# A change to a kernel

A Trainium2 kernel in raw Bass. Each change is traced through the code before it is run; then its result is given, and at the end why.

## The inputs

From the reference program:

~~~python
kernel_name = 'mk_decoder_postln_d2_seqx_r4_0d7c41'
~~~

The reference program's inputs, by name, type and shape:

~~~text
x: float32 [4, 512, 256]
ctx_1024: float32 [4, 1601, 256]
mask_BxS2_bk0: bool [4, 1601]
L0_attn_Wqkv: float32 [256, 768]
L0_attn_bqkv: float32 [768]
L0_attn_Wout: float32 [256, 256]
L0_attn_bout: float32 [256]
L0_attn_omega: float32 [2, 16, 16, 32]
L0_attn_quad_nodes: float32 [2]
L0_attn_quad_weights: float32 [2]
L0_xattn_W: float32 [256, 512]
L0_xattn_b: float32 [256]
L0_ffn_Wr: float32 [256, 8]
L0_ffn_br: float32 [8]
L0_ffn_ln_g: float32 [256]
L0_ffn_ln_b: float32 [256]
L0_ffn_W1: float32 [8, 256, 1024]
L0_ffn_b1: float32 [8, 1024]
L0_ffn_W2: float32 [8, 1024, 256]
L0_ffn_b2: float32 [8, 256]
L1_attn_in_proj_weight: float32 [3072, 256]
L1_attn_in_proj_bias: float32 [3072]
L1_attn_out_proj_weight: float32 [256, 1024]
L1_attn_out_proj_bias: float32 [256]
L1_xattn_kv_gate: float32 []
L1_xattn_gamma_media: float32 [256]
L1_xattn_beta_media: float32 [256]
L1_xattn_gamma_lat: float32 [256]
L1_xattn_beta_lat: float32 [256]
L1_xattn_Wq: float32 [256, 512]
L1_xattn_Wk: float32 [256, 512]
L1_xattn_Wv: float32 [256, 512]
L1_xattn_Wout: float32 [512, 256]
L1_ffn_gate_w: float32 [256, 8]
L1_ffn_w1: float32 [8, 256, 1024]
L1_ffn_b1: float32 [8, 1024]
L1_ffn_w2: float32 [8, 1024, 256]
L1_ffn_b2: float32 [8, 256]
~~~

## The kernel

This version passes the check below. Parts that the changes do not touch are left out, as marked.

~~~python
from contextlib import ExitStack
import numpy as np
import concourse.bass as bass
from concourse import mybir
F32 = mybir.dt.float32
F32R = mybir.dt.float32r
I32 = mybir.dt.int32
U32 = mybir.dt.uint32
U8 = mybir.dt.uint8
BF16 = mybir.dt.bfloat16
ALU = mybir.AluOpType
ACT = mybir.ActivationFunctionType
AX_X = mybir.AxisListType.X
P = 128
B, S, D = 4, 512, 256
KD = D // P
J = S // P
T = B * J
# ... lines 19 to 26 left out
def layer0_attention(nc, sc, g):
    ctx = ExitStack()
    numbers = g["a_sems"] = []
    with ctx:
        def sb(name, shape, dt=F32):
            return ctx.enter_context(nc.sbuf_tensor("a_" + name, shape, dt))
        def sem(name):
            s = ctx.enter_context(nc.semaphore("a_" + name))
            numbers.append(s.num)
# ... lines 36 to 115 left out
        def uses(g_, place):
            b, s = g_ // J + 1, g_ % J
            made = []
            if s == 0 and place == 0 and 0 < b <= B:
                made += [("R", b - 1, n) for n in (2, 3)]
            if b < B:
                t = b * J
                if s == 0 and (place < 3 or b == 0):
                    made += [("qk", t + place), ("v", t + place)]
                elif s == 1:
                    made += {0: [("T", t), ("T", t + 1)], 1: [("qk", t + 3), ("v", t + 3)] if b else [], 3: [("T", t + 2), ("T", t + 3)]}.get(place, [])
                elif s >= 2:
                    n = 2 * PLACES * (s - 2) + 2 * place
                    made += [("f", b) + f for f in FEATURES[n:n + 2]]
                if s == 3 and place == 3:
                    made += [("R", b, n) for n in (0, 1)]
            return made
# ... lines 133 to 139 left out
        for g_ in STEPS:
            for place in range(PLACES):
                for use in uses(g_, place):
                    USE[use] = len(BY_NUMBER)
                    BY_NUMBER.append(use)
# ... lines 145 to 694 left out
def experts(nc, top, g, layer):
    C = layer + 1
# ... lines 697 to 700 left out
    with ctx:
        def sb(name, shape, dt=F32):
            return ctx.enter_context(nc.sbuf_tensor("f%d_%s" % (layer, name), shape, dt))
        def sem(name):
            return ctx.enter_context(nc.semaphore("f%d_%s" % (layer, name)))
# ... lines 706 to 716 left out
        def load_expert(eng, e):
            if e >= 1:
                eng.wait_ge(w_loaded, 32 * e)
            eng.dma_start(w1[:, e * KD * F:(e + 1) * KD * F], g["L%d_ffn_w1" % layer][e]).then_inc(w_loaded, 16)
            eng.dma_start(w2[:, e * KF * D:(e + 1) * KF * D], g["L%d_ffn_w2" % layer][e]).then_inc(w_loaded, 16)
# ... lines 722 to 745 left out
def dispatch(nc, g, layer, source, target, tile_expert, gates, gather, load_expert, b1, b2, lncols, b_loaded):
    C = layer + 1
    N = T * C
    NT = tiles_of(C)
    PARTS = 4
    NP = N // PARTS
    COUNTS, RANKS, PLACED = 0, 1, 2
    PS, LG, ones = g["PS"], g["LG"], g["ones"]
    ctx = ExitStack()
    with ctx:
        def sb(name, shape, dt=F32):
            return ctx.enter_context(nc.sbuf_tensor("d%d_%s" % (layer, name), shape, dt))
        def sem(name):
            s = ctx.enter_context(nc.semaphore("d%d_%s" % (layer, name)))
            g["e_sems"][layer].append(s.num)
            return s
        before = sb("before", [P, P], BF16)
# ... lines 763 to 770 left out
        number = sb("number", [P, N])
        limits = sb("limits", [P, T])
        less = sb("less", [P, E])
        again = sb("again", [P, E, N + 1])
# ... lines 775 to 779 left out
        oh = sb("oh", [P, (N + 1) * E], BF16)
        ex = sb("ex", [P, T, E])
        gd = sb("gd", [P, T])
        cum = sb("cum", [P, E, N + 1])
# ... lines 784 to 786 left out
        base = sb("base", [P, E, N])
        at = sb("at", [P, E, N])
        slotf = sb("slotf", [P, N])
        slot = sb("slot", [P, N], I32)
        tile_of = sb("tile_of", [P, N], I32)
        place_of = sb("place_of", [P, N], I32)
        in_tile = sb("in_tile", [P, N, NT], BF16)
        here = sb("here", [P, N, P], BF16)
        names = sb("names", [P, N, 2, NT], BF16)
# ... lines 796 to 800 left out
        oh_ready, counted, ranked = sem("oh_ready"), sem("counted"), sem("ranked")
# ... lines 802 to 808 left out
        def _(sp):
# ... lines 810 to 821 left out
            sp.dma_start(b1[:], g["L%d_ffn_b1" % layer]).then_inc(b_loaded, 16)
            sp.dma_start(b2[:], g["L%d_ffn_b2" % layer]).then_inc(b_loaded, 16)
        @block.gpsimd
        def _(pool):
# ... lines 826 to 842 left out
            nc.gpsimd.iota(spare_i[:], [[P, NT]], base=(N + 1) * P, channel_multiplier=1).then_inc(more_consts, 1)
            nc.gpsimd.iota(token_i[:], [[1, 1]], base=0, channel_multiplier=1).then_inc(more_consts, 1)
            nc.gpsimd.tensor_scalar(number[:], iotaf[:, 0:N], 1.0, None, ALU.add).then_inc(more_consts, 1)
# ... lines 846 to 863 left out
        def _(dve):
# ... lines 865 to 890 left out
            dve.wait_ge(counted, 1)
            flat = lambda a: a[:].rearrange("p e n -> p (e n)")
            link(nc.vector.tensor_tensor_scan(flat(cum), flat(again), PS[:, COUNTS, 0:(N + 1) * E], 0.0, ALU.mult, ALU.add))
            link(nc.vector.tensor_tensor(more[:], cum[:, :, N:N + 1].to_broadcast([P, E, T]),
# ... lines 895 to 897 left out
            link(nc.vector.scalar_tensor_tensor(base[:], tend[:, 0:E, None].to_broadcast([P, E, N]), float(P), cum[:, :, 0:N],
                                                ALU.mult, ALU.add))
            dve.wait_ge(ranked, 1)
            link(nc.vector.tensor_tensor(at[:], PS[:, RANKS, 0:N * E].rearrange("p (e n) -> p e n", e=E), base[:], ALU.add))
# ... lines 902 to 907 left out
            nc.vector.tensor_tensor(in_tile[:], tile_of[:, :, None].to_broadcast([P, N, NT]),
                                    iota[:, None, 0:NT].to_broadcast([P, N, NT]), ALU.is_equal).then_inc(in_tile_ready, 1)
            for q in range(PARTS):
# ... lines 911 to 913 left out
                if q == 0:
                    dve.wait_ge(in_tile_ready, 1)
                    nc.vector.tensor_tensor(names[:, :, 0, :], in_tile[:], number[:, :, None].to_broadcast([P, N, NT]), ALU.mult)\
# ... lines 917 to 938 left out
        def _(pe):
            pe.wait_ge(consts, 5)
            pe.wait_ge(oh_ready, 1)
            nc.tensor.matmul(PS[:, COUNTS, 0:(N + 1) * E], all_ones[:], by_expert, start=True, stop=True).then_inc(counted, 1)
            nc.tensor.matmul(PS[:, RANKS, 0:N * E], before[:], by_expert[:, :, 1:], start=True, stop=True).then_inc(ranked, 1)
            pe.wait_ge(tokens_named, 1)
            pe.wait_ge(tiles_named, 1)
            for q in range(PARTS):
                pe.wait_ge(here_ready, q + 1)
                for m in range(q * NP, (q + 1) * NP):
                    mm = nc.tensor.matmul(PS[:, PLACED, 0:2 * NT], here[:, m, :],
                                          names[:, m].rearrange("p i j -> p (i j)"), start=(m == 0), stop=(m == N - 1))
            mm.then_inc(all_placed, 1)
def multiply(nc, g, layer, w1, w2, b1, b2, lncols, target, tile_expert, xin, xin_loaded, gather, load_expert,
             w_loaded, b_loaded, load_results):
    C = layer + 1
# ... lines 955 to 962 left out
    with ctx:
        def sb(name, shape, dt=F32):
            return ctx.enter_context(nc.sbuf_tensor("m%d_%s" % (layer, name), shape, dt))
        def sem(name):
            s = ctx.enter_context(nc.semaphore("m%d_%s" % (layer, name)))
            g["e_sems"][layer].append(s.num)
# ... lines 969 to 1112 left out
def collect(nc, g, layer, gates, room, yg, loaded, GROUP, load_results):
    C = layer + 1
# ... lines 1115 to 1117 left out
    with ctx:
        def sb(name, shape, dt=F32):
            return ctx.enter_context(nc.sbuf_tensor("c%d_%s" % (layer, name), shape, dt))
        def sem(name):
            s = ctx.enter_context(nc.semaphore("c%d_%s" % (layer, name)))
            g["e_sems"][layer].append(s.num)
# ... lines 1124 to 1216 left out
    at = (-(-g["S2"] // P) - half // D) * D
# ... lines 1218 to 1229 left out
def layer1_attention(nc, top, g):
    ctx = ExitStack()
    with ctx:
        def sb(name, shape, dt=F32):
            return ctx.enter_context(nc.sbuf_tensor("l1_" + name, shape, dt))
        def sem(name):
            return ctx.enter_context(nc.semaphore("l1_" + name))
# ... lines 1237 to 1265 left out
        CT = -(-S2 // P)
# ... lines 1267 to 1377 left out
        def _(act):
# ... lines 1379 to 1422 left out
            def weigh_to(grp, made, end):
                for part in range(made, end):
                    weigh(grp, part)
                return max(made, end)
# ... lines 1427 to 1430 left out
            for grp in range(J - 1):
                made = 0
                for u in range(USES):
# ... lines 1434 to 1438 left out
                    made = weigh_to(grp, made, min(made + (0 if u < 2 else 3 if u < 6 else 2), 16 if u < 6 else 24 if u < 10 else 32))
# ... lines 1440 to 1470 left out
        def _(dve):
# ... lines 1472 to 1526 left out
            def score(grp, i, product):
                s, t = PAIRS[i]
                if i in POOL_PAIRS:
                    k = POOL_PAIRS.index(i)
# ... lines 1531 to 1535 left out
            def own(i):
                return i - sum(p < i for p in POOL_PAIRS)
# ... lines 1538 to 1549 left out
            for grp in range(J):
                product = {}
                for i in range(B * B + 1):
                    for m in {0: (0, 1), 1: (2, 3), 3: (4,), 4: (5,), 6: (6,), 8: (7,)}.get(i, ()) if grp >= 1 else ():
# ... lines 1554 to 1563 left out
                    if i >= 1:
                        score(grp, i - 1, product.get(i - 1))
# ... lines 1566 to 1699 left out
                    if s + 1 < B:
                        turn_out(grp, s + 1)
                    project(grp, s)
                if grp + 1 < J:
                    for u in range(VF, USES):
                        fill(grp + 1, u)
HX, HDX = 8, 64
PX = HX * HDX
PAIRS_X = HX // 2
def layer1_cross(nc, top, g):
    S2 = g["S2"]
    KEYS = S2 + S
    CT = -(-S2 // P)
    LAST = S2 - (CT - 1) * P
    KT = -(-KEYS // P)
    QN = 256
    SPAN = 2 * QN
    UB = PAIRS_X * (S // QN)
    UNITS = B * UB
    NG = 5
    EDGES = [0, 4, 8, 11, 14, KT]
    TILES = [range(EDGES[i], EDGES[i + 1]) for i in range(NG)]
    PIECES = [(0, 2), (2, 4), (4, 6), (6, 8), (8, 10), (10, 11), (11, 13), (13, 14), (14, 16), (16, KT)]
    NPC = len(PIECES)
    LOWERED = [sum(b <= e for a, b in PIECES) for e in EDGES[1:]]
    SUMS = 9
    SUMMED = [1, 3, 5, 6, SUMS]
    RB, ACC, AVB, MB = 4, 5, 6, 7
    ctx = ExitStack()
    with ctx:
        def sb(name, shape, dt=F32):
            return ctx.enter_context(nc.sbuf_tensor("x_" + name, shape, dt))
        def sem(name):
            return ctx.enter_context(nc.semaphore("x_" + name))
        PS, X, LG, ident, ones = g["PS"], g["X"], g["LG"], g["ident"], g["ones"]
        wv, wo, most = g["x_wv"], g["x_wo"], g["x_most"]
        wq = sb("wq", [P, KD, PX])
        wk = sb("wk", [P, KD, PX])
        wg = sb("wg", [P, KD, E])
        cols = sb("cols", [P, 4 * KD + 1])
        mask8 = sb("mask8", [P, B * KT], U8)
        maskf = sb("maskf", [P, B * KT])
        NS = CT + J
        bn, mv, ve, rs = sb("bn", [P, NS, 6]), sb("mv", [P, NS, 2]), sb("ve", [P, NS]), sb("rs", [P, NS])
        nmu, shift = sb("nmu", [P, NS]), sb("shift", [P, NS])
        bn2, mv2, ve2, rs2 = sb("bn2", [P, J, 6]), sb("mv2", [P, J, 2]), sb("ve2", [P, J]), sb("rs2", [P, J])
        nmu2, shift2 = sb("nmu2", [P, J]), sb("shift2", [P, J])
        ln = sb("ln", [P, J, D])
        kvT = sb("kvT", [P, 2, KD, KT * P])
        latT = sb("latT", [P, KD, S])
        ks = sb("ks", [P, KT * P])
        qs = sb("qs", [P, 2, S])
        vs = sb("vs", [P, 2, KT, 2 * HDX])
        pt = sb("pt", [P, 2, KT, SPAN])
        total2 = sb("total2", [P, 2, SPAN])
        total = sb("total", [P, SPAN])
        nm = sb("nm", [P, 2, SPAN // P])
        rb = sb("rb", [P, QN])
        o = sb("o", [P, PAIRS_X, S])
        x5T = sb("x5T", [P, 2, KD, P])
        w_loaded, mask_loaded, cx_loaded = sem("w_loaded"), sem("mask_loaded"), sem("cx_loaded")
        cols_loaded, wk_loaded, wq_loaded = sem("cols_loaded"), sem("wk_loaded"), sem("wq_loaded")
        consts, mask_ready = sem("consts"), sem("mask_ready")
        stats_ready, eps_added, rs_ready, ln_ready = sem("stats_ready"), sem("eps_added"), sem("rs_ready"), sem("ln_ready")
        negated, shift_ready, gated = sem("negated"), sem("shift_ready"), sem("gated")
        chain = sem("chain")
        ring_done, moved, read = sem("ring_done"), sem("moved"), sem("read")
        s_done, s_moved, s_most = sem("s_done"), sem("s_moved"), sem("s_most")
        t_done, nm_ready, m_done, lowered, exp_done = sem("t_done"), sem("nm_ready"), sem("m_done"), sem("lowered"), sem("exp_done")
        summed, av_done, o_ready = sem("summed"), sem("av_done"), sem("o_ready")
        last_out, last_read, last_turned = sem("last_out"), sem("last_read"), sem("last_turned")
        last_moved, last_logits, LG_ready = sem("last_moved"), sem("last_logits"), sem("LG_ready")
        mv2_ready, eps2_added, rs2_ready, x5_ready = sem("mv2_ready"), sem("eps2_added"), sem("rs2_ready"), sem("x5_ready")
        negated2, shift2_ready = sem("negated2"), sem("shift2_ready")
        block = ctx.enter_context(nc.Block(no_gpsimd_drain=True))
        SLOTS = range(-1, UNITS + 1)
        FIRST = 10
        STATS_DONE = {(0, 0): 1}
        for b in range(1, B):
            for part in range(2):
# ... lines 1780 to 1786 stand in the diff
        def exists(u):
            return 0 <= u < UNITS
        CGROUPS = [("ctx", t, min(4, CT - t)) for t in range(0, CT, 4)] + [("lat", 0, J)]
        def turns(b, i):
            return [("N", b, i, k) for k in range(KD)]
        def uses(s, gi):
            made = []
            if s == -1:
                if gi == 0:
                    for i in range(len(CGROUPS) - 1):
                        made += turns(0, i)
                    made += [("K", 0, 0, c) for c in range(PURE)] + turns(0, len(CGROUPS) - 1)
                    made += [("q", 0, 0)] + [("K", 0, 0, c) for c in range(PURE, NG)]
                return made
            b, i = s // UB, s % UB
            p = i // 2
            if exists(s):
                if i % 2 == 0:
                    made += [("K", b, p, NG - 1)] if gi == 0 and s > 0 else []
                    made.append(("V", b, p, gi))
                else:
# ... lines 1808 to 1821 stand in the diff
        def lead(s, gi):
            return [use for use in uses(s, gi)[:1] if s >= 0 and use[0] in "qKV"]
        def trail(s, gi):
            return uses(s, gi)[len(lead(s, gi)):]
        BY_ACT = "NqKVx"
        USE, MOVED, READ, BY_NUMBER = {}, {}, {}, []
        for s in SLOTS:
            for gi in range(NG):
                for use in uses(s, gi):
                    USE[use] = len(BY_NUMBER)
                    BY_NUMBER.append(use)
                    kept = MOVED if use[0] in BY_ACT else READ
                    kept[use] = len(kept) + 1
        EARLY_BANKS = (RB, AVB, MB)
        EARLY_USES = len(uses(-1, 0))
        def bank(use):
            n = USE[use]
            return PS[:, EARLY_BANKS[n % 3] if n < EARLY_USES else RB, :]
        def before(n):
            return n - 3 if n < EARLY_USES else n - 1
        def released(eng, use):
            if use[0] in BY_ACT:
                eng.wait_ge(moved, MOVED[use])
            else:
                eng.wait_ge(read, READ[use])
        def last_turn(b):
            return ("N", b, len(CGROUPS) - 1, KD - 1)
        def width(t0, nt):
            return min(S2, (t0 + nt) * P) - t0 * P
        def key_cols(c):
            return slice(EDGES[c] * P, EDGES[c + 1] * P)
        def piece_of(t):
            return next(k for k, (lo, hi) in enumerate(PIECES) if lo <= t < hi)
        def scores_at(u, t):
            k = piece_of(t)
            first = 2 * ((u * NPC + k) % 2)
            at = t - PIECES[k][0]
            return first, slice(at * QN, (at + 1) * QN)
        def moved_before(m):
            return m // NPC * KT + PIECES[m % NPC][1]
        def context_tile(i):
            n = 2 * P1 // D
            return g["x_cx"][i // n][0:P if i < CT - 1 else LAST, i % n, :]
        def source(b, i):
            if i < CT:
                np_ = P if i < CT - 1 else LAST
                rows = context_tile(i)
                return rows, rows, np_
            return X[:, b * J + i - CT, :], ln[:, i - CT, :], P
        @block.sync
        def _(sp):
            sp.dma_start(cols[:], g["L1_xattn_cols"]).then_inc(cols_loaded, 16)
            sp.dma_start(wk[:], g["L1_xattn_Wk"]).then_inc(wk_loaded, 16)
            sp.dma_start(wq[:], g["L1_xattn_Wq"]).then_inc(wq_loaded, 16)
            sp.dma_start(mask8[:], g["mask"]).then_inc(mask_loaded, 16)
            for dst, src in ((wv, "L1_xattn_Wv"), (wo, "L1_xattn_Wout"), (wg[:], "L1_ffn_gate")):
                sp.dma_start(dst, g[src]).then_inc(w_loaded, 16)
            def store_rows(b):
                sp.wait_ge(x5_ready, J * (b + 1))
                first, n = b * J, J if b + 1 < B else J - 1
                sp.dma_start(g["xr1"][(first + 1) * P:(first + 1 + n) * P, :].rearrange("(t p) d -> p t d", p=P),
                             X[:, first:first + n, :]).then_inc(g["xr1_stored"], 16)
                if b + 1 == B:
                    sp.dma_start(g["xr1"][0:P, :], X[:, T - 1, :]).then_inc(g["xr1_stored"], 16)
            for b in range(1, B):
                sp.wait_ge(ring_done, USE[("N", b - 1, len(CGROUPS) - 2, KD - 1)] + 1)
                load_rows(sp, g, b, cx_loaded)
                if b >= 2:
                    store_rows(b - 2)
            store_rows(B - 2)
            store_rows(B - 1)
            sp.wait_ge(w_loaded, 16 * 3)
            sp.wait_ge(cx_loaded, 48 * (B - 1))
        @block.gpsimd
        def _(pool):
            def rstd(b, part):
                n = STATS_DONE[b, part]
                pool.wait_ge(stats_ready, n)
                at = slice(CT if b == 0 else FIRST * part, FIRST if part == 0 and b >= 1 else NS)
                nc.gpsimd.tensor_scalar(ve[:, at], mv[:, at, 1], LN_EPS, None, ALU.add).then_inc(eps_added, 1)
                nc.gpsimd.tensor_scalar(nmu[:, at], mv[:, at, 0], -1.0, None, ALU.mult).then_inc(negated, 1)
                pool.wait_ge(eps_added, n)
                if b >= 1:
                    pool.wait_ge(ln_ready, b * NS - CT)
# ... lines 1906 to 1923 left out
            def add_up(u, k):
                tile = pt[:, u % 2]
                pool.wait_ge(exp_done, u * NG + (1, 2, 2, 3, 4, 4, 5, 5, 5)[k])
# ... lines 1927 to 1931 left out
                elif k == 7:
                    if u >= 1:
                        pool.wait_ge(av_done, u * NG)
# ... lines 1935 to 1939 left out
            for s in SLOTS:
                b, i = s // UB, s % UB
                for gi in range(NG):
# ... lines 1943 to 1946 left out
                    for u, ks_ in ((s - 2, {0: (4, 5), 1: (6, 7, 8)}), (s - 1, {1: (0,), 2: (1, 2), 3: (3,)})):
                        if exists(u) and u < UNITS - 1:
                            for k in ks_.get(gi, ()):
# ... lines 1950 to 1954 left out
            pool.wait_ge(av_done, u * NG)
            nc.gpsimd.tensor_tensor(total[:], total2[:, 0, :], total2[:, 1, :], ALU.add).then_inc(summed, 1)
            for half in range(2):
                at = slice(2 * half, 2 * half + 2)
                pool.wait_ge(mv2_ready, J * (B - 1) + 2 * half + 2)
                nc.gpsimd.tensor_scalar(ve2[:, at], mv2[:, at, 1], LN_EPS, None, ALU.add).then_inc(eps2_added, 1)
                pool.wait_ge(eps2_added, B + half)
                nc.gpsimd.tensor_tensor(rs2[:, at], ve2[:, at], g["mhalf"][:].to_broadcast([P, 2]), ALU.pow).then_inc(rs2_ready, 1)
        @block.scalar
        def _(act):
            def move(use):
                act.wait_ge(ring_done, USE[use] + 1)
                src = bank(use)
                if use[0] == "N":
                    _, b, i, k = use
                    kind, t0, nt = CGROUPS[i]
                    if kind == "lat":
                        dst, wd, at = latT[:, k, :], S, 2 * KD
                    else:
                        wd, at = width(t0, nt), 0
                        dst = kvT[:, b % 2, k, t0 * P:t0 * P + wd]
                    ins = nc.scalar.activation(dst, src[:, 0:wd], ACT.Identity, bias=cols[:, at + KD + k:at + KD + k + 1],
                                               scale=cols[:, at + k:at + k + 1])
                elif use[0] == "q":
                    ins = nc.scalar.mul(qs[:, use[2] % 2, :], src, HDX ** -0.5)
                elif use[0] == "K":
                    at = key_cols(use[3])
                    ins = nc.scalar.copy(ks[:, at], src[:, 0:at.stop - at.start])
                elif use[0] == "V":
                    ts = TILES[use[3]]
                    ins = nc.scalar.copy(vs[:, use[2] % 2, ts.start:ts.stop, :],
                                         src[:, 0:len(ts) * 2 * HDX].rearrange("p (t d) -> p t d", t=len(ts)))
                else:
                    _, b, half = use
                    if (b, half) > (0, 0):
                        act.wait_ge(ring_done, USE[("L", b - 1, 1) if half == 0 else ("L", b, 0)] + 1)
                    ins = nc.scalar.copy(x5T[:].rearrange("p j k n -> p (j k n)"), src)
                ins.then_inc(moved, 1)
                if use[0] == "N" and use == last_turn(use[1]):
                    gate(use[1])
            def gate(b):
                act.wait_ge(moved, MOVED[last_turn(b)])
                for k in range(KD):
                    ins = nc.scalar.activation(kvT[:, b % 2, k, S2:KEYS], latT[:, k, :], ACT.Copy, scale=cols[:, 4 * KD:4 * KD + 1])
                ins.then_inc(gated, 1)
            def normalise(b, i):
                src, dst, np_ = source(b, i)
                if i in (0, FIRST):
                    act.wait_ge(shift_ready, STATS_DONE[b, i // FIRST])
                nc.scalar.activation(dst, src, ACT.Identity, bias=shift[0:np_, i:i + 1], scale=rs[0:np_, i:i + 1])\
                    .then_inc(ln_ready, 1)
            def exponent(u, c):
                act.wait_ge(lowered, u * NPC + LOWERED[c])
                p_ = pt[:, u % 2, EDGES[c]:EDGES[c + 1], :]
                nc.scalar.activation(p_, p_, ACT.Exp).then_inc(exp_done, 1)
            act.wait_ge(cols_loaded, 16)
            for s in SLOTS:
                if s == 0:
                    act.wait_ge(mask_ready, 1)
                for gi in range(NG):
                    for use in lead(s, gi):
                        if not (exists(s if gi else s - 1) and trail(s, gi)):
                            move(use)
                    if gi == 0 and exists(s - 2):
                        exponent(s - 2, NG - 1)
                    for use in trail(s, gi):
                        if use[0] in BY_ACT:
                            move(use)
                    if exists(s):
                        b = s // UB
                        for t in TILES[gi]:
                            act.wait_ge(s_done, s * NPC + piece_of(t) + 1)
                            if t == TILES[gi].start and exists(s - 2):
                                act.wait_ge(av_done, (s - 2) * NG + gi + 1)
                                act.wait_ge(summed, (s - 2) * SUMS + SUMMED[gi])
                            first, half = scores_at(s, t)
                            nc.scalar.activation(pt[:, s % 2, t, :].rearrange("p (h n) -> p h n", h=2),
                                                 PS[:, first:first + 2, half], ACT.Identity,
                                                 bias=maskf[:, b * KT + t:b * KT + t + 1]).then_inc(s_moved, 1)
                    ahead = s + (gi + 1) // NG, (gi + 1) % NG
                    if exists(s) and s // UB + 1 < B:
                        at = s % UB * NG + gi
# ... lines 2037 to 2043 stand in the diff
                            act.wait_ge(shift2_ready, b)
                        x = X[:, (b - 1) * J + j, :]
                        nc.scalar.activation(x, x, ACT.Identity, bias=shift2[:, j:j + 1], scale=rs2[:, j:j + 1])\
                            .then_inc(x5_ready, 1)
                    if exists(s) and trail(*ahead):
                        for use in lead(*ahead):
                            move(use)
                    if gi > 0 and exists(s - 1):
                        exponent(s - 1, gi - 1)
            exponent(UNITS - 1, NG - 1)
            for half in range(2):
                act.wait_ge(last_turned, half + 1)
                if half == 0:
                    act.wait_ge(ring_done, USE[("L", B - 2, 1)] + 1)
                else:
                    act.wait_ge(last_logits, 1)
                nc.scalar.copy(x5T[:].rearrange("p j k n -> p (j k n)"), PS[:, FINAL_TURN[half], :]).then_inc(last_moved, 1)
        @block.vector
        def _(dve):
            n = [0]
            def token(ins):
                n[0] += 1
                ins.then_inc(chain, 1)
                return n[0]
            def link(ins):
                dve.wait_ge(chain, token(ins))
            def stats(b, i):
                src, _, np_ = source(b, i)
                if i == 0:
                    dve.wait_ge(cx_loaded, 48 * b)
                    if b >= 1:
                        dve.wait_ge(shift_ready, STATS_DONE[b - 1, 1 if b >= 2 else 0])
                return token(nc.vector.bn_stats(bn[0:np_, i, :], src))
            def aggregate(b, i, after):
                _, _, np_ = source(b, i)
                dve.wait_ge(chain, after)
                ins = nc.vector.bn_aggr(mv[0:np_, i, :], bn[0:np_, i, :])
                if i == NS - 1 or b >= 1 and i == FIRST - 1:
                    ins.then_inc(stats_ready, 1)
            def normalise(b, i):
                src, dst, np_ = source(b, i)
                if i == CT:
                    dve.wait_ge(rs_ready, STATS_DONE[b, 0])
                nc.vector.tensor_scalar(dst, src, mv[0:np_, i, 0:1], rs[0:np_, i:i + 1], ALU.subtract, ALU.mult)\
                    .then_inc(ln_ready, 1)
            def taken(use):
                src = bank(use)
                dve.wait_ge(ring_done, USE[use] + 1)
                if use[0] == "O":
                    _, b, half = use
                    for i in range(2):
                        j = 2 * half + i
                        x = X[:, b * J + j, :]
                        ins = nc.vector.tensor_tensor(x, src[:, i * D:(i + 1) * D], x, ALU.add)
                        if i == 0:
                            first = token(ins)
                    ins.then_inc(read, 1)
                    for i in range(2):
                        j = 2 * half + i
                        if i == 0:
                            dve.wait_ge(chain, first)
                        else:
                            dve.wait_ge(read, READ[use])
                        link(nc.vector.bn_stats(bn2[:, j, :], X[:, b * J + j, :]))
                        nc.vector.bn_aggr(mv2[:, j, :], bn2[:, j, :]).then_inc(mv2_ready, 1)
                else:
                    first = use[1] * J + 2 * use[2]
                    nc.vector.tensor_copy(LG[:, first:first + 2, :], src[:, 0:2 * E].rearrange("p (j e) -> p j e", e=E))\
                        .then_inc(read, 1)
            latest = {}
            def highest(u, t):
                n = u * KT + t
                dve.wait_ge(s_moved, n + 1)
                tile, acc = pt[:, u % 2, t, :], PS[:, ACC, :]
                if n >= 1:
                    dve.wait_ge(s_most, n)
                if t == 0:
                    ins = nc.vector.tensor_copy(acc, tile)
                elif t < KT - 1:
                    ins = nc.vector.tensor_tensor(acc, tile, acc, ALU.max)
                else:
                    if u >= 1:
                        dve.wait_ge(t_done, u)
                    ins = nc.vector.tensor_tensor(most[:], tile, acc, ALU.max)
                ins.then_inc(s_most, 1)
            def high(u):
                dve.wait_ge(t_done, u + 1)
                nc.vector.reduce_max(nm[:, u % 2, :], PS[:, MB, :].rearrange("p (j n) -> p j n", n=P), AX_X).then_inc(nm_ready, 1)
            def lower(u, k):
                if k == 0:
                    dve.wait_ge(m_done, u + 1)
                at = slice(*PIECES[k])
                p_ = pt[:, u % 2, at, :]
                nc.vector.tensor_tensor(p_, p_, PS[:, MB, None, :].to_broadcast([P, at.stop - at.start, SPAN]),
                                        ALU.subtract).then_inc(lowered, 1)
            def weighted(u):
                b, p, hq = unit(u)
                avb = FINAL_AVB if u == UNITS - 1 else AVB
                dve.wait_ge(av_done, u * NG + NG)
                link(nc.vector.reciprocal(rb[:], PS[:, avb, QN:2 * QN]))
                if b >= 1 and u % UB == 0:
                    dve.wait_ge(ring_done, USE[("O", b - 1, 1)] + 1)
# ... lines 2146 to 2152 stand in the diff
                aggregate(0, i, counted[0, i])
            for i in range(CT, NS):
                normalise(0, i)
            dve.wait_ge(mask_loaded, 16)
            nc.vector.tensor_scalar(maskf[:], mask8[:], -1e30, None, ALU.mult).then_inc(mask_ready, 1)
            for s in SLOTS:
                b, i = s // UB, s % UB
                for gi in range(NG):
# ... lines 2161 to 2181 stand in the diff
                    x = X[:, (B - 1) * J + 2 * half + i, :]
                    nc.vector.tensor_tensor(x, PS[:, FINAL_OUT[half], i * D:(i + 1) * D], x, ALU.add).then_inc(last_read, 1)
                for i in range(2):
                    j = 2 * half + i
                    dve.wait_ge(last_read, 2 * half + i + 1)
                    link(nc.vector.bn_stats(bn2[:, j, :], X[:, (B - 1) * J + j, :]))
                    nc.vector.bn_aggr(mv2[:, j, :], bn2[:, j, :]).then_inc(mv2_ready, 1)
            def last_norm(half):
                dve.wait_ge(rs2_ready, B + half)
                for j in (2 * half, 2 * half + 1):
                    x = X[:, (B - 1) * J + j, :]
                    nc.vector.tensor_scalar(x, x, mv2[:, j, 0:1], rs2[:, j:j + 1], ALU.subtract, ALU.mult).then_inc(x5_ready, 1)
            def last_choice(half):
                dve.wait_ge(last_logits, half + 1)
                first = (B - 1) * J + 2 * half
                nc.vector.tensor_copy(LG[:, first:first + 2, :],
                                      PS[:, FINAL_LOGITS[half], 0:2 * E].rearrange("p (j e) -> p j e", e=E)).then_inc(LG_ready, 1)
            last_residual(0)
            weighted(UNITS - 1)
            last_norm(0)
            last_residual(1)
            last_choice(0)
            last_norm(1)
            last_choice(1)
            dve.wait_ge(LG_ready, 2)
        @block.tensor
        def _(pe):
            def fill(use):
                n = USE[use]
                if before(n) >= 0:
                    released(pe, BY_NUMBER[before(n)])
                out = bank(use)
                kind = use[0]
                if kind == "N":
                    _, b, i, k = use
                    group, t0, nt = CGROUPS[i]
                    if b == 0 and group == "ctx":
                        pe.wait_ge(g["x_normal_first"], t0 + nt)
                    else:
                        pe.wait_ge(ln_ready, b * NS - CT + (NS if group == "lat" else t0 + nt))
                    for t in range(nt):
                        if group == "lat":
                            src, np_ = ln[:, t, k * P:(k + 1) * P], P
                        else:
                            np_ = P if t0 + t < CT - 1 else LAST
                            src = context_tile(t0 + t)[:, k * P:(k + 1) * P]
                        mm = nc.tensor.transpose(out[:, t * P:t * P + np_], src, ident[0:np_, 0:np_])
                elif kind == "q":
                    _, b, p = use
                    released(pe, last_turn(b))
                    if b == 0:
                        pe.wait_ge(wq_loaded, 16)
                    for k in range(KD):
                        mm = nc.tensor.matmul(out, wq[:, k, p * P:(p + 1) * P], latT[:, k, :], start=(k == 0), stop=(k == KD - 1))
                elif kind == "K":
                    _, b, p, c = use
                    if (b, p) == (0, 0):
                        pe.wait_ge(wk_loaded, 16)
                    if b >= 1 or c >= PURE:
                        pe.wait_ge(gated, b + 1)
                    else:
                        released(pe, ("N", 0, c, KD - 1))
                    at = key_cols(c)
                    for k in range(KD):
                        mm = nc.tensor.matmul(out[:, 0:at.stop - at.start], wk[:, k, p * P:(p + 1) * P], kvT[:, b % 2, k, at],
                                              start=(k == 0), stop=(k == KD - 1))
                elif kind == "V":
                    _, b, p, c = use
                    pe.wait_ge(gated, b + 1)
                    for i, t in enumerate(TILES[c]):
                        for k in range(KD):
                            mm = nc.tensor.matmul(out[:, i * P:(i + 1) * P], kvT[:, b % 2, k, t * P:(t + 1) * P],
                                                  wv[:, k, p * P:(p + 1) * P], start=(k == 0), stop=(k == KD - 1))
                elif kind == "O":
                    _, b, half = use
                    pe.wait_ge(o_ready, (b + 1) * UB)
                    for i in range(2):
                        j = 2 * half + i
                        for p in range(PAIRS_X):
                            mm = nc.tensor.matmul(out[:, i * D:(i + 1) * D], o[:, p, j * P:(j + 1) * P], wo[:, p, :],
# ... lines 2262 to 2285 left out
            for s in SLOTS:
                if s == 0:
                    pe.wait_ge(w_loaded, 16 * 3)
                for gi in range(NG):
                    def weigh(u):
                        b, p, hq = unit(u)
                        pe.wait_ge(exp_done, u * NG + gi + 1)
# ... lines 2293 to 2301 left out
                        if gi == NG - 1:
# ... lines 2303 to 2307 left out
                    def scores():
# ... lines 2309 to 2311 left out
                        for t in TILES[gi]:
                            k = piece_of(t)
                            m = s * NPC + k
# ... lines 2315 to 2323 left out
                    def turned(u):
                        pe.wait_ge(s_most, u * KT + KT)
                        if u >= 1:
                            pe.wait_ge(lowered, u * NPC)
# ... lines 2328 to 2343 left out
                    if exists(s - 2):
                        weigh(s - 2)
                    if gi == 0 and exists(s - 1):
# ... lines 2347 to 2349 left out
                    if exists(s):
                        scores()
                    if gi == 0 and exists(s - 1):
# ... lines 2353 to 2357 left out
            for gi in range(NG):
                pe.wait_ge(exp_done, u * NG + gi + 1)
# ... lines 2360 to 2374 left out
            mm.then_inc(av_done, NG)
# ... lines 2376 to 2392 left out
def expert_inputs(a, layer, names):
    w1, b1, w2, b2 = (a["L%d_ffn_%s" % (layer, n)] for n in names)
    pre = "L%d_ffn_" % layer
# ... lines 2396 to 2530 left out
~~~

## The check

Each version is built for the chip and then run in the instruction-level simulator with its race detector on. The run must end, and the outputs must be finite and agree with the reference within bounds. A version can fail by a data race, a semaphore race, a deadlock, NaN or inf, wrong values, a read of memory that it has not written, or a refusal by the build. The simulator fills memory that was never written with NaN and refuses most reads of bytes that still belong to an earlier tile. The race detector takes semaphore waits and drains, with what follows from them, as order. Queue order serves between TensorE's matmuls and transposes, except in the row-tile case below; on another engine it does not order a compute instruction's write after an earlier compute instruction's read, whatever the distance. It also counts as data races, when nothing orders them, two engines on one PSUM bank and 32-partition quadrant, reads included; two matmuls from different row tiles of one tiling mode into one bank and quadrant; and two Pool instructions in which different Q7 cores both read or both write the same 16 partitions, the cores being counted from each operand's start partition. A wait on an engine's compute instruction covers its earlier compute instructions. Most reads of SBUF or PSUM bytes last written under another tensor's name are refused, padding included.

## Change 1, to the kernel above

~~~diff
--- before.py
+++ after.py
@@ -1780,7 +1780,7 @@
                 STATS_DONE[b, part] = len(STATS_DONE) + 1
         FINAL_AVB, FINAL_OUT, FINAL_TURN, FINAL_LOGITS = 2, (RB, 0), (1, 3), (ACC, AVB)
         POOLED = 10
-        TURN_SLOT = 5
+        TURNS = [(4, 4)] + [(5, gi) for gi in range(NG)] + [(6, gi) for gi in range(1, NG)]
         PURE = sum(e <= S2 // P for e in EDGES[1:])
         def unit(u):
             return u // UB, u % UB // 2, u % 2
@@ -1808,14 +1808,13 @@
                     nb, np_ = (b, p + 1) if p + 1 < PAIRS_X else (b + 1, 0)
                     if nb < B:
                         made.append(("K", nb, np_, gi - 1) if gi >= 1 else ("q", nb, np_))
-                at = (i - TURN_SLOT) * NG + gi
-                if b + 1 < B and 0 <= at < KD * len(CGROUPS):
-                    made.append(("N", b + 1) + divmod(at, KD))
+                if b + 1 < B and (i, gi) in TURNS:
+                    made.append(("N", b + 1) + divmod(TURNS.index((i, gi)), KD))
             if b >= 1:
                 if i == 2 and gi in (2, 4):
                     made.append(("O", b - 1, gi // 2 - 1))
-                if (i, gi) in ((4, 3), (4, 4)):
-                    made.append(("x" if gi == 3 else "L", b - 1, 0))
+                if (i, gi) in ((4, 1), (4, 3)):
+                    made.append(("x" if gi == 1 else "L", b - 1, 0))
                 if (i, gi) in ((7, 1), (7, 3)):
                     made.append(("x" if gi == 1 else "L", b - 1, 1))
             return made
@@ -2037,7 +2036,7 @@
                         k = at - 11 if at < 11 + FIRST else at - 14
                         if 0 <= k < NS and (at < 11 + FIRST or k >= FIRST):
                             normalise(s // UB + 1, k)
-                    j = {21: 0, 22: 1, 31: 2, 32: 3}.get(s % UB * NG + gi)
+                    j = {19: 0, 20: 1, 31: 2, 32: 3}.get(s % UB * NG + gi)
                     if UB <= s < UNITS and j is not None:
                         b = s // UB
                         if j == 0:
@@ -2146,7 +2145,21 @@
                 nc.vector.tensor_tensor(o[:, p, hq * QN:(hq + 1) * QN], PS[:, avb, 0:QN], rb[:], ALU.mult).then_inc(o_ready, 1)
             dve.wait_ge(consts, 2)
             counted = {}
-            STATS = {k if k < FIRST else k + 5: (k,) for k in range(NS)}
+            COUNTS = {1: {(0, 0): 2, (0, 1): 1, (0, 2): 1, (0, 3): 1, (1, 0): 3, (1, 1): 1, (1, 2): 1,
+                          (3, 0): 3, (3, 1): 1, (3, 2): 1, (4, 0): 2}}
+            for b in range(2, B):
+                COUNTS[b] = {(-1, 0): 2, (-1, 1): 1, (-1, 2): 1, (0, 0): 2, (0, 1): 1, (1, 0): 2, (1, 1): 1,
+                             (3, 0): 2, (3, 1): 1, (3, 2): 1, (4, 0): 2, (4, 1): 1}
+            pending = []
+            def measure(s, gi):
+                for b, k in pending:
+                    aggregate(b, k, counted[b, k])
+                pending.clear()
+                for b in range(1, B):
+                    for _ in range(COUNTS[b].get((s - (b - 1) * UB, gi), 0)):
+                        k = sum(at[0] == b for at in counted)
+                        counted[b, k] = stats(b, k)
+                        pending.append((b, k))
             for i in range(CT, NS):
                 counted[0, i] = stats(0, i)
             for i in range(CT, NS):
@@ -2161,21 +2174,21 @@
                     if exists(s - 1):
                         if gi == 0:
                             high(s - 1)
-                        for k in {1: range(0, 3), 2: range(3, 6), 3: range(6, 8), 4: range(8, 10)}.get(gi, ()):
+                            measure(s, 0)
+                        for k in {1: range(0, 3), 2: range(3, 6), 3: range(6, 8), 4: range(8, 9)}.get(gi, ()):
                             lower(s - 1, k)
                     if gi == NG - 1 and exists(s - 2):
                         weighted(s - 2)
+                    if gi == NG - 1 and exists(s - 1):
+                        lower(s - 1, NPC - 1)
                     for use in uses(s, gi):
                         if use[0] not in BY_ACT:
                             taken(use)
                     if exists(s):
                         for t in TILES[gi]:
                             highest(s, t)
-                    if exists(s) and b + 1 < B:
-                        for k in STATS.get(i * NG + gi, ()):
-                            counted[b + 1, k] = stats(b + 1, k)
-                        for k in STATS.get(i * NG + gi - 1, ()):
-                            aggregate(b + 1, k, counted[b + 1, k])
+                    if gi > 0:
+                        measure(s, gi)
             def last_residual(half):
                 dve.wait_ge(last_out, half + 1)
                 for i in range(2):
~~~

### Trace

1. The diff, hunk by hunk.
 (a) `TURN_SLOT` gives way to the list `TURNS`, which places the "N" uses of the next batch. These use ring banks and write `kvT` and `latT`.
 (b) `uses` takes "N" from `TURNS`. The "x" and "L" uses of half 0 move to (4,1) and (4,3). Affected: `USE`, `MOVED`, `READ`.
 (c) The scalar queue's x5 normalise moves from 21, 22 to 19, 20. It touches `X`, `x5_ready` and the `shift2_ready` wait.
 (d) `STATS` gives way to `COUNTS`, `pending` and `measure`. These touch `bn`, `mv`, `chain`, `stats_ready` and the `cx_loaded` wait.
 (e) In the vector loop, `measure(s, 0)` follows `high`, the last `lower` follows `weighted`, and `measure(s, gi)` stands at the end for gi > 0. The old stats and aggregate lines go.

2. Sizes. `UB` is 4 * (512 // 256) = 8 and `NG` is 5. `PIECES` ends in (16, KT), and a piece must fit one 512-column bank at `QN` = 256, so `KT` is 17 or 18. S is four tiles, so `CT` = `KT` - 4 and `NS` = `CT` + 4 = `KT`. The new counts for b >= 2 are 2+1+1+2+1+2+1+2+1+1+2+1 = 17, which fits `NS` = 17 and `CT` = 13. `CGROUPS` then has starts 0, 4, 8, 12 plus "lat", five groups and ten turns.

3. Hunk (a). `TURNS` has 1 + 5 + 4 = 10 entries, matching the ten turns. Index 0 is (4,4), index 4 is (5,3), index 6 is (6,1), index 7 is (6,2) and index 9 is (6,4). Does a turn need rows not yet normalised? The scalar queue normalises k = at - 11 for at 11 to 20, then k = at - 14 from at 24. Tile 3 falls at 14 = (2,4), before (4,4). Tile 11 falls at 25 = (5,0), before group 2 at (5,3). Tile 12 falls at (5,1), before (6,1). Tile 16 falls at 30 = (6,0), before (6,3). The fill also waits `ln_ready`, so this closes.

4. The early turn writes `kvT[:, (b + 1) % 2]` at (4,4), a half last read by the K and V fills of batch b-1. Could those still run? `move` waits `ring_done` for the new use, and that wait on a tensor instruction covers the earlier fills. Closed by `act.wait_ge(ring_done, USE[use] + 1)`.

5. Hunk (b). At (4,1) the list is V then x, at (4,3) V then L, at (4,4) V then N. Numbering follows the same `uses`, so the counts agree on all three queues. "O" half 0 is at (2,2), ahead of x at (4,1). The x5 normalises at 19 and 20 come after at 14, where "O" half 1 feeds `mv2`. How the x fill waits for `x5_ready` is in left-out lines. If it needs two rows of half 0, they are issued at (3,4) and (4,0), before (4,1). Nothing printed fails here.

6. Hunk (e), the moved `lower`. At gi 4, `weighted(s - 2)` waits `av_done` for the fifth group of s-2. That needs `exponent(s - 2, 4)`, which needs all ten `lowered` of s-2. Those were issued in slot s-1, pieces 3+3+2+1 and then the last one. So `weighted` does not wait on the piece placed behind it, and each slot still gives ten increments.

7. Hunk (d), operand safety. The first `stats` of a batch waits `cx_loaded` and the previous batch's `shift_ready`, which stands after all its aggregates and the reads of `mv` in between. Each `aggregate` waits its own token. For b = 2 the first call is at s = 7, gi 0. The load is released by turn 7 of batch 1, index (6,2) of slots 0 to 7. That is ahead of it, so no cycle arises there.

8. How many `stats` does batch 1 really get? `COUNTS[1]` lists 2+1+1+1+3+1+1+3+1+1+2 = 17, starting with `(0, 0): 2`. For gi 0 the sole call is `measure(s, 0)`, indented under `if gi == 0:`, itself under `if exists(s - 1):`. At s = 0, `exists(-1)` is `0 <= -1`, false. The other call is under `if gi > 0:`. So `measure(0, 0)` never runs, and its 2 entries are dropped without being made up, since `measure` looks up exact keys.

9. Batch 1 by hand, with k taken from the size of `counted`. (0,1) gives 0, (0,2) gives 1, (0,3) gives 2. (1,0) gives 3, 4, 5, then (1,1) gives 6 and (1,2) gives 7. Slot 2 has no entry. (3,0) gives 8, 9, 10, (3,1) gives 11, (3,2) gives 12, and (4,0) gives 13, 14. The total is 15, not 17. With (0,0) served, k = 9 would have been counted at (1,2) and aggregated at (1,3).

10. Who needs k = 9? `aggregate` increments `stats_ready` for b >= 1 at `i == FIRST - 1`, which is 9. It now comes at `measure(3, 1)`, after `stats(1, 9)` at (3,0). Pool's `rstd(1, 0)` waits `stats_ready` >= 2; batch 0 supplies 1. `shift_ready` for `STATS_DONE[1, 0]` = 2 belongs to this computation.

11. The scalar queue at s = 2, gi = 1 has at = 11 and k = 0, so it calls `normalise(1, 0)`, which does `act.wait_ge(shift_ready, 2)`. The queue is strict FIFO by the Trainium skill's PSUM page, and it stands there before any copy of slot 2, gi 2.

12. Can the vector queue still reach (3,1)? At (2,2) it issues `highest(2, t)` for `TILES[2]`, tiles 8 to 10. The first waits `s_moved` >= 2 * 17 + 8 + 1 = 43. The scalar queue has given 2 * 17 + 8 = 42 by the end of (2,1). The forty-third increment stands behind `normalise(1, 0)`. So the vector queue waits on scalar, scalar on Pool's shift, Pool on `stats_ready` 2, and that on a vector instruction in slot 3. The cycle is closed on every schedule.

13. Could another size undo it? With `NS` = 18 the call is skipped just the same and k = 9 is as late. Even past that point, 15 stats would never reach `NS - 1`, so the second part's `stats_ready` would be missing too.

14. Could a race come before slot 2? The batch 1 stats read `x_cx` after 48 increments of `cx_loaded`; the bn writes follow the `shift_ready` wait; the aggregates wait `chain`. The moved x and L uses first appear in batch 1, past the stall. The forecast is a deadlock in slot 2, caused by the skipped `measure(0, 0)`.

Verdict before the run: it deadlocks (chance of passing: 3 in 100).

### Result

The version deadlocked.

~~~text
DeadlockException: Deadlock detected!
simulate(): machine quiescent with 10 timeline(s) still parked — deadlock:
  Core 0: ACT waits for PL, PL waits for DVE, DVE waits for ACT.
  Core 0: ACT is stuck at I-12779 (Activation, kernel.py:2003): x_shift_ready (Sem244) is 1 and must be >= 2. PL I-11696 (TensorTensor, kernel.py:1909) would add 1, but comes 5 instructions after I-11689, where PL is stuck; 5 more instructions would add to it.
  Core 0: PL is stuck at I-11689 (TensorScalarPtr, kernel.py:1900): x_stats_ready (Sem239) is 1 and must be >= 2. DVE I-15134 (BNStatsAggregate, kernel.py:2079) would add 1, but comes 48 instructions after I-15063, where DVE is stuck; 4 more instructions would add to it.
  Core 0: DVE is stuck at I-15063 (EventSemaphore, just before kernel.py:2122): x_s_moved (Sem251) is 42 and must be >= 43. ACT I-12787 (Activation, kernel.py:2030) would add 1, but comes 4 instructions after I-12779, where ACT is stuck; 501 more instructions would add to it.
  Core 0: SP is stuck at I-11647 (DMACopy, kernel.py:1227): x_ring_done (Sem247) is 30 and must be >= 60. PE I-17739 (Matmult, kernel.py:2266) would add 1, but comes 6 instruc
~~~

## Trying a fix

Steps 8 to 12 found it: PL lacks `x_stats_ready` 2, ACT `x_shift_ready` 2, DVE `x_s_moved` 43, because `measure(0, 0)` is skipped. The repair must run that call without `exists(s - 1)`, which only `high` needs; this also restores all 17 statistics.

~~~diff
--- before.py
+++ after.py
@@ -2172,8 +2172,9 @@
                 b, i = s // UB, s % UB
                 for gi in range(NG):
+                    if gi == 0:
+                        if exists(s - 1):
+                            high(s - 1)
+                        measure(s, 0)
                     if exists(s - 1):
-                        if gi == 0:
-                            high(s - 1)
-                            measure(s, 0)
                         for k in {1: range(0, 3), 2: range(3, 6), 3: range(6, 8), 4: range(8, 9)}.get(gi, ()):
                             lower(s - 1, k)
~~~

With `(0, 0)` served, k = 9 is aggregated at (1,3) and k = 16 at (4,1), ahead of the scalar waits at (2,1) and (4,4). The new wait on `cx_loaded` at (0,0) depends only on turns of slot -1. The remaining risk is the x5 normalise moved to 19: the Pool lines behind `shift2_ready` are left out, and a late place there would deadlock in batch 1. Chance of passing: 80 in 100.

The patched version passed the check.

The run confirms that the patch cures the deadlock; the patched version was not run on a chip. It writes no new wait line, though the call that now runs at (0, 0) brings with it the waits inside `stats`. It gives up no part of the change, whose hunks were not tested alone. Two corrections: "which only `high` needs" is false, since `lower(s - 1, k)` needs `exists(s - 1)` too, and the patch keeps it there. "depends only on turns of slot -1" guesses at the left-out `load_rows`.

## Why change 1 failed

The rule is from the code: a wait deadlocks when its increment is queued behind another blocked wait in the same cycle. Before the change the statistics stood under `if exists(s) and b + 1 < B:`, which holds at s = 0. A chip would hang too. The skill page on hangs names unsatisfiable semaphore waits as a cause, and its PSUM page gives these queues as strict FIFO.

The trace in hindsight. The forecast was right. Step 8 decided it, and steps 9 to 12 carried the slip through to the cycle that the message shows. The count of 42 in the message also settles step 2's doubt: 2 * KT + 8 = 42 gives `KT` = 17.

Step 5's question about the x fill rests on left-out lines, and so does step 7's claim about what `shift_ready` stands after. Step 13's shortfall of 15 stats against 17 is the same fault, not run past the stall; the patched version serves the missing two.

To carry over. When a change alters a table looked up by exact key, or moves the lookup under another guard, list every key and check that the call is reached for it, the first slot and its guards included. Where items are numbered by a running count, one skipped key can delay the later signals and lose the last, so compare the slot of each signalling item with the slot of its waiter.
